# Router logits in split fp16 over four turning banks, with the low half made on VectorE and the routing passes regrouped

A Trainium2 kernel in raw Bass, reviewed for correctness before it was run.

## The reference

~~~python
import numpy as np
import jax
import jax.numpy as jnp
def _softmax(x, axis=-1):
    return jax.nn.softmax(x, axis=axis)
def _gelu(x):
    return jax.nn.gelu(x, approximate=True)
def _silu(x):
    return jax.nn.silu(x)
def _sigmoid(x):
    return jax.nn.sigmoid(x)
def _layernorm(x, axis=-1, eps=1e-05):
    m = jnp.mean(x, axis=axis, keepdims=True)
    v = jnp.var(x, axis=axis, keepdims=True)
    return (x - m) / jnp.sqrt(v + eps)
def _scatter_add(tgt, idx, src, axis=0):
    return tgt.at[idx].add(src)
def _segment_sum(src, seg, n):
    return jax.ops.segment_sum(src, seg, n)
kernel_name = 'mk_gnn_ffn_d1_gnn_r8_99539a'
def setup_inputs(seed: int=0):
    np.random.seed(seed)
    _w = jnp.asarray
    def _rec_inputs():
        import jax
        import jax.numpy as jnp
        _gk = jax.random.key(seed)
        x = -0.0002117 + 1 * jax.random.normal(jax.random.fold_in(_gk, 1), (12500, 256), jnp.float32)
        src = jax.random.randint(jax.random.fold_in(_gk, 2), (200000,), 0, 12500, jnp.int32)
        dst = jax.random.randint(jax.random.fold_in(_gk, 3), (200000,), 0, 12500, jnp.int32)
        _o = jnp.argsort(dst, stable=True)
        src = src[_o]
        dst = dst[_o]
        return (x, src, dst)
    x, src, dst = _rec_inputs()
    def _L0_gnn_setup():
        import jax, jax.numpy as jnp
        import numpy as np
        N_NODES = 12500
        N_EDGES = 400000
        IN_FEATS = 256
        OUT_FEATS = 256
        key = jax.random.key(seed)
        k1, k2, k3, k4 = jax.random.split(key, 4)
        x = jax.random.normal(k1, (N_NODES, IN_FEATS), dtype=jnp.float32)
        edge_index = jax.random.randint(k2, (2, N_EDGES), 0, N_NODES, dtype=jnp.int64)
        bound = 1.0 / np.sqrt(2 * IN_FEATS)
        W = jax.random.uniform(k3, (OUT_FEATS, 2 * IN_FEATS), minval=-bound, maxval=bound, dtype=jnp.float32)
        b = jax.random.uniform(k4, (OUT_FEATS,), minval=-bound, maxval=bound, dtype=jnp.float32)
        return {'x': x, 'edge_index': edge_index, 'W': W, 'b': b}
    _L0_gnn_all = _L0_gnn_setup()
    _L0_gnn_in = {k: v for k, v in _L0_gnn_all.items() if k in ('W', 'b')}
    del _L0_gnn_all
    def _L0_ffn_setup():
        import jax, jax.numpy as jnp
        import numpy as np
        NUM_EXPERTS = 8
        TOP_K = 2
        B, S, D = (8, 1024, 256)
        def _moe(tokens, router_w, w1, b1, w2, b2):
            N = tokens.shape[0]
            E = router_w.shape[0]
            logits = tokens.astype(jnp.float32) @ router_w.astype(jnp.float32).T
            probs = jax.nn.softmax(logits, axis=-1)
            rw, re = jax.lax.top_k(probs, TOP_K)
            if TOP_K > 1:
                rw = rw / jnp.maximum(rw.sum(-1, keepdims=True), 1e-12)
            rw = rw.astype(tokens.dtype)
            combine = jnp.zeros((N, E), tokens.dtype).at[jnp.arange(N)[:, None], re].set(rw)
            out = tokens
            for e in range(E):
                h = jax.nn.gelu(tokens @ w1[e] + b1[e], approximate=False)
                y = h @ w2[e] + b2[e]
                out = out + combine[:, e:e + 1] * y
            return out
        key = jax.random.key(seed)
        ks = jax.random.split(key, 4)
        scale = 1.0 / np.sqrt(D).astype(np.float32)
        return {'input_embeddings': jax.random.normal(ks[0], (B, S, D), jnp.float32), 'router_w': jax.random.normal(ks[1], (NUM_EXPERTS, D), jnp.float32) * scale, 'w1': jax.random.normal(ks[2], (NUM_EXPERTS, D, D), jnp.float32) * scale, 'b1': jnp.zeros((NUM_EXPERTS, D), jnp.float32), 'w2': jax.random.normal(ks[3], (NUM_EXPERTS, D, D), jnp.float32) * scale, 'b2': jnp.zeros((NUM_EXPERTS, D), jnp.float32)}
    _L0_ffn_all = _L0_ffn_setup()
    _L0_ffn_in = {k: v for k, v in _L0_ffn_all.items() if k in ('router_w', 'w1', 'b1', 'w2', 'b2')}
    del _L0_ffn_all
    return {'x': x, 'src': src, 'dst': dst, 'L0_gnn_W': _L0_gnn_in['W'], 'L0_gnn_b': _L0_gnn_in['b'], 'L0_ffn_router_w': _L0_ffn_in['router_w'], 'L0_ffn_w1': _L0_ffn_in['w1'], 'L0_ffn_b1': _L0_ffn_in['b1'], 'L0_ffn_w2': _L0_ffn_in['w2'], 'L0_ffn_b2': _L0_ffn_in['b2']}
def reference(x, src, dst, L0_gnn_W, L0_gnn_b, L0_ffn_router_w, L0_ffn_w1, L0_ffn_b1, L0_ffn_w2, L0_ffn_b2):
    import jax
    import jax.numpy as jnp
    def _L0_gnn_ref(x, edge_index, W, b):
        import jax, jax.numpy as jnp
        import numpy as np
        N_NODES = 12500
        N_EDGES = 400000
        IN_FEATS = 256
        OUT_FEATS = 256
        dst, src = (edge_index[0], edge_index[1])
        agg = jnp.zeros_like(x).at[dst].set(x[src])
        h = jnp.concatenate((x, agg), axis=-1)
        return h @ W.T + b
    def _L0_ffn_ref(input_embeddings, router_w, w1, b1, w2, b2):
        import jax, jax.numpy as jnp
        import numpy as np
        NUM_EXPERTS = 8
        TOP_K = 2
        B, S, D = (8, 1024, 256)
        def _moe(tokens, router_w, w1, b1, w2, b2):
            N = tokens.shape[0]
            E = router_w.shape[0]
            logits = tokens.astype(jnp.float32) @ router_w.astype(jnp.float32).T
            probs = jax.nn.softmax(logits, axis=-1)
            rw, re = jax.lax.top_k(probs, TOP_K)
            if TOP_K > 1:
                rw = rw / jnp.maximum(rw.sum(-1, keepdims=True), 1e-12)
            rw = rw.astype(tokens.dtype)
            combine = jnp.zeros((N, E), tokens.dtype).at[jnp.arange(N)[:, None], re].set(rw)
            out = tokens
            for e in range(E):
                h = jax.nn.gelu(tokens @ w1[e] + b1[e], approximate=False)
                y = h @ w2[e] + b2[e]
                out = out + combine[:, e:e + 1] * y
            return out
        b, s, d = input_embeddings.shape
        tokens = input_embeddings.reshape(b * s, d)
        return _moe(tokens, router_w, w1, b1, w2, b2).reshape(b, s, d)
    edge_index = jnp.stack([src, dst])
    x = x + _L0_gnn_ref(_layernorm(x, axis=-1), edge_index, L0_gnn_W, L0_gnn_b)
    x = x + _L0_ffn_ref(_layernorm(x, axis=-1)[None], L0_ffn_router_w, L0_ffn_w1, L0_ffn_b1, L0_ffn_w2, L0_ffn_b2)[0]
    return x
_drawn_inputs = setup_inputs
def setup_inputs(seed=0):
    import zlib
    import numpy as np
    out = dict(_drawn_inputs(seed))
    spreads = {'L0_ffn_b1': (0.0, 0.349), 'L0_ffn_b2': (0.0, 0.1)}
    factors = {}
    for name, (base, spread) in spreads.items():
        noise = np.random.default_rng([zlib.crc32(name.encode()), seed]).standard_normal(out[name].shape)
        drawn = base * np.exp(spread * noise) if base else spread * noise
        out[name] = jnp.asarray(drawn.astype(out[name].dtype))
    for name, factor in factors.items():
        out[name] = (out[name] * factor).astype(out[name].dtype)
    return out
~~~

## The kernel before

This version passed the check below.

Parts that the change does not touch are left out, as marked.

~~~python
import concourse.bass as bass
from concourse import mybir
from concourse.alu_op_type import AluOpType as ALU
from contextlib import ExitStack
P = 128
N = 12500
D = 256
E = 8
EDGES = 200000
T = (N + P - 1) // P
TAIL = N - (T - 1) * P
NP = T * P
CH = 125
NCH = EDGES // CH
GC = 32
NG = NCH // GC
BITS = 7
EXP0 = 16
POW0 = 4 * 6
ND = NG // 2
LAG = 2
IB = ND - LAG
PA = ND + 1
KP, KR = 100, 4
H1, H2 = 4, 25
TP = H1 * H2
assert TP >= T
KEY = 16384
B = 7
NB = T // B
G = E * (E - 1) // 2
NT = (N + G * (P - 1)) // P
AHEAD = 4
NW = (NT + AHEAD - 1) // AHEAD
EBITS = 3
ROW = D + 4
PADID = NP - 1
DEPTH = 8
BLK = 9
PAIRS = T // 2
LBANK = [2, 3, 6, 7]
PBANK = [4, 5, 0, 1, 6, 7]
RG = 28
ROUTED = [(n, min(RG, T - n)) for n in range(0, T, RG)]
PIECES = [(n, B) for n in range(0, T - B, B)] + [(91, 4), (95, 3)]
TURNED = [(n, t, min(2, first + more - t)) for n, (first, more) in enumerate(PIECES) for t in range(first, first + more, 2)]
OB = 7
SCALE = 64.0
EPS = 1e-5
def gathered(n):
    return 16 * sum(PIECES[k][1] for k in range(n % 2, n + 1, 2))
def turned(t):
    return sum(at < t for _, at, _ in TURNED)
class Count:
    def __init__(self, eng, sem):
        self.eng, self.sem, self.base, self.n = eng, sem, 0, 0
    def start(self, base):
        self.base, self.n = base, 0
    def done(self, instruction):
        instruction.then_inc(self.sem, 1)
# ... lines 61 to 63 left out
def gnn_moe(nc, x, src_cols, edge_rows, wg, bg, rw, w1, b1, w2, b2, out):
    f32, f16, bf16, i32, u16, u8 = (mybir.dt.float32, mybir.dt.float16, mybir.dt.bfloat16, mybir.dt.int32, mybir.dt.uint16,
                               mybir.dt.uint8)
    ACT = mybir.ActivationFunctionType
    AX = mybir.AxisListType
    ds = bass.ds
    SIZE = {f32: 4, i32: 4, f16: 2, bf16: 2, u16: 2}
    agg_rows = nc.dram_tensor("agg_rows", [NP + P, D], f32).ap()
    tok_rows = nc.dram_tensor("tok_rows", [NP, ROW], f32).ap()
    key_rows = nc.dram_tensor("key_rows", [NCH, 2 * CH], i32).ap()
    ctx = ExitStack()
    with ctx:
        def sb(name, shape, dt):
            return ctx.enter_context(nc.sbuf_tensor(name, shape, dt))
        def sem(name):
            return ctx.enter_context(nc.semaphore(name))
# ... lines 80 to 123 left out
        class Arena:
            def __init__(self, base, size):
                self.at, self.base, self.size = 0, base, size
            def take(self, shape, dt):
# ... lines 128 to 133 left out
                names = "abcdef"[:len(shape) - 1]
                if len(names) > 1:
                    a = a.rearrange(f"p ({' '.join(names)}) -> p {' '.join(names)}",
                                    **{k: s for k, s in zip(names, shape[1:])})
                return a
        xs = Arena(big, T * D * 4).take([P, T, D], f32)
        one = Arena(arena, arena_bytes)
        lo7 = one.take([CH, NCH], bf16)
# ... lines 142 to 154 left out
        xn = one.take([P, 2, 2, D], f32)
        xh = one.take([P, 2, 2 * D], f16)
        xl = one.take([P, 2, 2 * D], f16)
        pb = one.take([P, 2, 2 * D], f32)
        wst = one.take([P, 2, 2 * D], f32)
        wgf = wst.rearrange("p k d -> p (k d)")
        onesh = one.take([P, P], f16)
        brow = one.take([P, D], f16)
        bpart = xn[0:1, 0, :, :].rearrange("p a d -> p (a d)").bitcast(f16)[:, 0:3 * D].rearrange("p (n d) -> p n d", d=D)
        brest = pb[0:1, 0, 0:D]
        two = Arena(arena, arena_bytes)
        t32 = Arena(arena, arena_bytes).take([P, 2, B, D], f32)
        er = two.take([P, 2, B, 2 * CH], i32)
        found = two.take([P, B, CH], f32)
        wm = two.take([P, B], f32)
        wmi = two.take([P, B], i32)
        wabs = two.take([P, B], f32)
        pg = two.take([P, 2, B, D], f32)
        tT = two.take([P, 2, 2 * D], f32)
        b2t = two.take([P, E, D], f32)
        three = Arena(big, T * D * 4)
        lgc, ohc = (three.take([P, RG, E], f32) for _ in range(2))
        mx, q1, q2, m2 = (three.take([P, T], f32) for _ in range(4))
        av, bv, uu, vv, ww = (three.take([P, RG], f32) for _ in range(5))
        pidp = three.take([P, T], bf16)
        hot = three.take([P, PAIRS, G, 2], bf16)
        e2v, dv, rv, is1, is2, w2v, w1a, w2a, w1b, w2b = (three.take([P, T], f32) for _ in range(10))
        placed = three.take([P, PAIRS, G, 2], f32)
        counts = three.take([G, T], f32)
        upto = three.take([G, T], f32)
        zeros = three.take([G, T], f32)
        before_i = three.take([G, T], i32)
        part_i = three.take([G, 2, T], i32)
        base = three.take([64, T], bf16)
        gcol = three.take([G, 4], f32)
        gcol_i = three.take([G, 2], i32)
        ntb = three.take([G, 2], bf16)
# ... lines 192 to 206 left out
        xg = four.take([P, DEPTH, ROW], f32)
        xth = four.take([P, 4, 2 * P], f16)
        xtl = four.take([P, 4, 2 * P], f16)
        h32 = four.take([P, 2, 4 * P], f32)
        hh = four.take([P, 4, 4 * P], f16)
        hl = four.take([P, 4, 4 * P], f16)
        ob = four.take([P, DEPTH, D], f32)
        bank = [ctx.enter_context(nc.psum_tensor(f"bank{i}", [P, 512], f32)) for i in range(8)]
# ... lines 215 to 221 left out
        self_taken = sem("self_taken")
        std_ready, ln_ready, var_ready = sem("std_ready"), sem("ln_ready"), sem("var_ready")
        onehots_ready, onehots_used, last_ready, last_taken = (sem("onehots_ready"), sem("onehots_used"),
                                                               sem("last_ready"), sem("last_taken"))
        xn_ready, xt_ready, xh_ready, xl_ready = sem("xn_ready"), sem("xt_ready"), sem("xh_ready"), sem("xl_ready")
        rest_ready, w_high = sem("rest_ready"), sem("w_high")
        g_ready, self_added, agg_copied = sem("g_ready"), sem("self_added"), sem("agg_copied")
        brow_zeroed, bparts_ready, s_brows = sem("brow_zeroed"), sem("bparts_ready"), sem("s_brows")
        agg_stored = [sem("agg_stored0"), sem("agg_stored1")]
        s_brow = sem("s_brow")
        cid_ready, scaled = sem("cid_ready"), sem("scaled")
        er_full = [sem("er_full0"), sem("er_full1")]
        er_used, gat_ready = sem("er_used"), sem("gat_ready")
        consts3_ready = sem("consts3_ready")
        s_b2, b2_scaled = sem("s_b2"), sem("b2_scaled")
        pg_full = [sem("pg_full0"), sem("pg_full1")]
        pg_used = sem("pg_used")
        t_ready, tt_ready, ttc_ready, lg_ready = sem("t_ready"), sem("tt_ready"), sem("ttc_ready"), sem("lg_ready")
        rows_stored = [sem("rows_stored0"), sem("rows_stored1")]
        m2_ready, lexp_ready = sem("m2_ready"), sem("lexp_ready")
        meta_ready, meta_stored = sem("meta_ready"), sem("meta_stored")
        hot_ready, counts_ready, nt_ready, start_ready = (sem("hot_ready"), sem("counts_ready"), sem("nt_ready"),
                                                          sem("start_ready"))
        ends_ready, spread_ready, place_ready, tabp_ready, tab_ready = (
            sem("ends_ready"), sem("spread_ready"), sem("place_ready"), sem("tabp_ready"), sem("tab_ready"))
        on_ready, on_used, gidx_ready = sem("on_ready"), sem("on_used"), sem("gidx_ready")
        onhi_ready, onval_ready = sem("onhi_ready"), sem("onval_ready")
        xg_full = [sem(f"xg_full{i}") for i in range(DEPTH)]
        xd_ready, xth_ready, xtl_ready, h_ready, gelu_ready, hh_ready, hl_ready, y_ready = (
            sem(n) for n in ("xd_ready", "xth_ready", "xtl_ready", "h_ready", "gelu_ready", "hh_ready", "hl_ready",
                             "y_ready"))
        bias_ready, biases_ready, res_ready, oa_ready, o_ready = (
            sem(n) for n in ("bias_ready", "biases_ready", "res_ready", "oa_ready", "o_ready"))
        out_stored = [sem(f"out_stored{i}") for i in range(DEPTH)]
        block = ctx.enter_context(nc.Block())
        x_chunk = T // len(s_x)
        keys = [w2s[w][c].rearrange("p e d -> p (e d)").bitcast(i32)[0:KP, 0:KR * 2 * CH]
                for w in range(2) for c in range(2)]
# ... lines 260 to 263 left out
        def tile(i, u, d):
            return i + (u + d) // DEPTH, (u + d) % DEPTH
        def wait_tile(eng, semaphore, i, u, more):
            count = i * DEPTH + (u + more)
            if not isinstance(count, int) or count > 0:
                eng.wait_ge(semaphore, count)
        def schedule(eng, step):
            known = {}
            if eng is nc.tensor:
                for j in range(-2, NT + 2):
                    load_experts(eng, known, 0, j)
# ... lines 275 to 299 left out
        def _(sp):
            def load_x(c):
                n = x_chunk if c < len(s_x) - 1 else x_chunk - 1
                sp.dma_start(xs[:, c * x_chunk:c * x_chunk + n, :], tokens(x, c * x_chunk, n)).then_inc(s_x[c], 16)
            sp.dma_start(srcs, src_cols).then_inc(s_src, 16)
            sp.wait_ge(s_src, 16)
            sp.dma_start(bgs[:, :], bg.rearrange("(a d) -> a d", a=1).broadcast_to([P, D])).then_inc(s_small, 16)
            load_x(0)
            sp.dma_start(wgf, wg).then_inc(s_wg, 16)
            sp.dma_start(rws[:, :, :].rearrange("p a e -> p (a e)"), rw).then_inc(s_small, 16)
            sp.dma_start(b1s[:, :, :].rearrange("p a e -> p (a e)"), b1).then_inc(s_small, 16)
            for q in range(4):
# ... lines 312 to 321 left out
            sp.wait_ge(zeroed, 1)
            sp.dma_start(xs[0:TAIL, T - 1, :], x[(T - 1) * P:N, :]).then_inc(s_x[-1], 16)
            def load_weight(w, e, k):
                sp.dma_start(wst[:, k, :].rearrange("p (c f) -> p c f", c=2),
# ... lines 326 to 356 left out
            for n, (first, more) in enumerate(PIECES):
                sp.wait_ge(t_ready, first + more)
                sp.dma_start(tok_rows[first * P:(first + more) * P, 0:D].rearrange("(s p) d -> p s d", p=P),
                             t32[:, n % 2, 0:more, :]).then_inc(rows_stored[n % 2], 16)
            sp.wait_ge(meta_ready, 1)
            sp.dma_start(tok_rows[:, D:ROW].rearrange("(t p) m -> p t m", p=P), meta[:, :, :]).then_inc(meta_stored, 16)
            for k in range(DEPTH):
                sp.wait_ge(out_stored[k], 16 * len(range(k, NT, DEPTH)))
        @block.gpsimd
        def _(pool):
# ... lines 367 to 374 left out
            did.done(gp.iota(pow2[:, :].bitcast(f32), [[1, NG]], POW0 // 4, 0, allow_small_or_imprecise_dtypes=True))
            gp.memset(xs[:, T - 1, :], 0.0).then_inc(zeroed, 1)
            gp.memset(eps[:, :], EPS).then_inc(iota_ready, 1)
            gp.iota(nid[:, :], [[P, T]], 0, 1, allow_small_or_imprecise_dtypes=True).then_inc(consts_ready, 1)
# ... lines 379 to 429 left out
            for n, (first, more) in enumerate(PIECES):
                pool.wait_ge(gat_ready, (first + more - 1) // B + 1)
                if n >= 2:
                    pool.wait_ge(pg_used, n - 1)
# ... lines 434 to 440 left out
            for k in range(2):
                pool.wait_ge(rows_stored[k], 16 * len(PIECES[k::2]))
            pool.wait_ge(gidx_ready, 1)
            pool.wait_ge(meta_stored, 16)
# ... lines 445 to 453 left out
        def _(act):
# ... lines 455 to 480 left out
            def root(k):
                sc.activation(stdb[:, k, :], sqb[:, k, :], ACT.Sqrt, bias=eps[:, :], scale=1.0 / D).then_inc(std_ready, 1)
            def deviation(p, k):
                act.wait_ge(var_ready, p - PA + 1)
                sc.activation(stdb[:, k, :], mvb[:, k, :, 1], ACT.Sqrt, bias=eps[:, :]).then_inc(std_ready, 1)
            def take_self(i, k):
                sc.activation(xs[:, ds(2 * i, 2), :].rearrange("p a d -> p (a d)"), bank[2 + k][:, :], ACT.Copy,
                              scale=1.0 / SCALE).then_inc(self_taken, 1)
            def normalise(i, k):
                act.wait_ge(ln_ready, i + 1)
                for h in range(2):
                    t = 2 * i + h
                    sc.activation(xn[:, k, h, :], xs[:, ds(t, 1), :].rearrange("p a d -> p (a d)"), ACT.Identity,
                                  bias=nmr[:, ds(t, 1)], scale=rstd[:, ds(t, 1)]).then_inc(xn_ready, 1)
            def take_high(i, k, first):
                act.wait_ge(xt_ready, i + 1)
                if not first:
                    act.wait_ge(g_ready, i - 1)
                sc.activation(xh[:, k, :], bank[k][:, :], ACT.Copy).then_inc(xh_ready, 1)
            def take_low(i, k, first):
                act.wait_ge(rest_ready, i + 1)
                if not first:
                    act.wait_ge(g_ready, i - 1)
                sc.activation(xl[:, k, :], bank[7][:, :], ACT.Copy).then_inc(xl_ready, 1)
            def take_products(i, k, first):
                act.wait_ge(g_ready, i + 1)
                if not first:
                    act.wait_ge(agg_stored[k], 8 * (i - k))
                sc.activation(pb[:, k, :], bank[5 + k][:, :], ACT.Copy, scale=1.0 / SCALE).then_inc(agg_copied, 1)
            def high_weight(m, k, ws, e):
                act.wait_ge(s_wst[k], 8 * (m - k) + 16)
# ... lines 512 to 559 left out
            for d in range(4):
                act_pair(d, d % 2)
            for c in range(1, 2 * PA // x_chunk + 1):
                act.wait_ge(s_x[c], 16)
            with act.Fori(2, ND // 2) as j:
                for k in range(2):
                    act_pair(2 * j + k, k)
            act_pair(ND - 1, (ND - 1) % 2)
            for m in range(E):
                act_pair(ND + m, (ND + m) % 2, groups=False, ws=w1s, e=m)
            act.wait_ge(s_keys, 64)
            for m in range(E, 2 * E):
                act_pair(ND + m, (ND + m) % 2, groups=False, ws=w2s, e=m - E)
            for d in range(ND + 2 * E, T // 2 + LAG):
                act_pair(d, d % 2, groups=False)
            def copy_transposed(m):
                _, t, n = TURNED[m]
                act.wait_ge(tt_ready, t + n)
                if m >= 2:
                    act.wait_ge(lg_ready, m - 1)
                sc.activation(tT[:, m % 2, 0:n * D], bank[m % 2][:, 0:n * D], ACT.Copy).then_inc(ttc_ready, 1)
            m = 0
            for n, (first, more) in enumerate(PIECES):
                if n == 2:
                    act.wait_ge(s_b2, 16)
                    flat = b2t.rearrange("p e d -> p (e d)")
                    sc.activation(flat, flat, ACT.Copy, scale=SCALE).then_inc(b2_scaled, 1)
                act.wait_ge(var_ready, T // 2 - PA + n + 1)
                sc.activation(std[:, first:first + more], mv[:, first:first + more, 1], ACT.Sqrt,
                              bias=eps[:, :]).then_inc(std_ready, 1)
                act.wait_ge(ln_ready, T // 2 + n + 1)
                if n >= 2:
                    act.wait_ge(rows_stored[n % 2], 16 * (n // 2))
                for s in range(more):
                    t = first + s
                    sc.activation(t32[:, n % 2, s, :], xs[:, t, :], ACT.Identity, bias=nmr[:, t:t + 1],
                                  scale=rstd[:, t:t + 1]).then_inc(t_ready, 1)
                    if n >= 1 and s == 1:
                        copy_transposed(m)
                        m += 1
                while m + 1 < len(TURNED) and TURNED[m + 1][0] == n:
                    copy_transposed(m)
                    m += 1
            copy_transposed(m)
            act.wait_ge(m2_ready, 1)
            sc.activation(e2v, m2, ACT.Exp).then_inc(lexp_ready, 1)
            for k in range(PAIRS // OB):
                act.wait_ge(onhi_ready, k + 1)
                if k >= 2:
                    act.wait_ge(on_used, k - 1)
                sc.activation(onval[:, k % 2, 0, :, :, :].rearrange("p t j q -> p (t j q)"),
                              onhi[:, k % 2, :, :, :].rearrange("p t j q -> p (t j q)"), ACT.Copy,
                              scale=pone[:, :]).then_inc(onval_ready, 1)
            act.wait_ge(tab_ready, 1)
            act.wait_ge(b2_scaled, 1)
            def high_tokens(i, u):
                wait_tile(act, xd_ready, i, u, 1)
                wait_tile(act, h_ready, i, u, -3)
                sc.activation(xth[:, u % 4, :], bank[u % 2][:, 0:2 * P], ACT.Copy).then_inc(xth_ready, 1)
            def high_hidden(i, u):
                wait_tile(act, gelu_ready, i, u, 1)
                wait_tile(act, y_ready, i, u, -3)
                sc.activation(hh[:, u % 4, :], h32[:, u % 2, :], ACT.Copy).then_inc(hh_ready, 1)
            def gelu(i, u, e):
                wait_tile(act, h_ready, i, u, 1)
                wait_tile(act, hl_ready, i, u, -1)
                for x in range(2):
                    for f in range(2):
                        at = (2 * x + f) * P
                        last = sc.activation(h32[:, u % 2, at:at + P], bank[2 + u % 2][:, at:at + P], ACT.Gelu,
                                             bias=b1s[:, ds(e[x], 1), f], scale=1.0 / SCALE)
                last.then_inc(gelu_ready, 1)
            def first_bias(i, u, e):
                if not isinstance(i, int) or i > 0:
                    act.wait_ge(out_stored[u], 16 * i)
                sc.activation(ob[:, u, :], b2t[:, ds(e[0], 1), :].rearrange("p a d -> p (a d)"), ACT.Identity,
                              bias=xg[:, u, D + 1:D + 2], scale=xg[:, u, D + 2:D + 3]).then_inc(bias_ready, 1)
            def act_step(i, u, j, known):
                if j is None or 0 <= j - 1 < NT:
# ... lines 639 to 647 left out
        def _(pe):
# ... lines 649 to 684 left out
            def node_transposes(i, k, first):
# ... lines 686 to 688 left out
                for h in range(2):
                    for c in range(2):
                        last = mm(bank[k][:, h * D + c * P:h * D + (c + 1) * P], xn[:, k, h, c * P:(c + 1) * P],
                                  ident[:, :], start=True, stop=True)
                last.then_inc(xt_ready, 1)
            def node_rest(i, k, first=False):
                if not first:
                    pe.wait_ge(xl_ready, i)
                for h in range(2):
                    for c in range(2):
                        mm(bank[7][:, h * D + c * P:h * D + (c + 1) * P], xn[:, k, h, c * P:(c + 1) * P],
                           ident[:, :], start=(h == 0 and c == 0), stop=False)
                pe.wait_ge(xh_ready, i + 1)
                mm(bank[7][:, :], nidenth[:, :], xh[:, k, :], start=False, stop=True).then_inc(rest_ready, 1)
            def pe_pair(d, k, groups=True):
                known = isinstance(d, int)
                i = d - LAG
                if groups:
                    groups_of_chunks(d)
                if not known or 0 <= i + 1 < T // 2:
                    node_transposes(i + 1, 1 - k, known and i + 1 < 2)
                if not known or i >= 0:
                    node_linear(i, k, known and i < 2, groups)
                if not known or 0 <= i + 1 < T // 2:
                    node_rest(i + 1, 1 - k, known and i + 1 < 1)
            pe_pair(0, 0)
            pe.wait_ge(s_brows, 48)
            for d in range(1, 4):
                pe_pair(d, d % 2)
            with pe.Fori(2, ND // 2) as j:
                for k in range(2):
                    pe_pair(2 * j + k, k)
            pe_pair(ND - 1, (ND - 1) % 2)
            for d in range(ND, T // 2 + LAG):
                pe_pair(d, d % 2, groups=False)
            pe.wait_ge(consts3_ready, 10)
            def logit(m):
                n, first, more = TURNED[m]
                pe.wait_ge(ttc_ready, m + 1)
                for h in range(more):
                    t = first + h
                    to = bank[LBANK[t // RG]][:, t % RG * E:(t % RG + 1) * E]
                    for c in range(2):
                        last = mm(to, tT[:, m % 2, h * D + c * P:h * D + (c + 1) * P], rws[:, c, :],
                                  start=(c == 0), stop=(c == 1))
                last.then_inc(lg_ready, 1)
            for m, (n, first, more) in enumerate(TURNED):
                if m >= 2:
                    pe.wait_ge(ttc_ready, m - 1)
                for h in range(more):
                    t = first + h
                    pe.wait_ge(t_ready, t + 1)
                    for c in range(2):
                        last = nc.tensor.transpose(bank[m % 2][:, h * D + c * P:h * D + (c + 1) * P],
                                                   t32[:, n % 2, t - PIECES[n][0], c * P:(c + 1) * P], ident[:, :])
                    last.then_inc(tt_ready, 1)
                if m >= 1:
                    logit(m - 1)
            logit(len(TURNED) - 1)
            blocks = [(n, min(n + BLK, PAIRS)) for n in range(0, PAIRS, BLK)]
            def count(n):
                pe.wait_ge(hot_ready, n + 1)
                first, more = ROUTED[n]
                for t in range(first, first + more):
                    last = mm(bank[2][0:G, t:t + 1], hot[:, t // 2, :, t % 2], ones[:, 0:1], start=True, stop=True)
                return last
            def places_in(n, lhs, what, k):
                first, end = blocks[n]
                return mm(bank[PBANK[n]][:, 0:(end - first) * 2 * G], lhs,
                          what[:, first:end, :, :].rearrange("p t g q -> p (t g q)"), start=(k == 0), stop=(k == 1))
            for n in range(3):
                count(n)
            for n in range(4):
                places_in(n, tri, hot, 0)
            count(3).then_inc(counts_ready, 1)
            for n in range(4, 6):
                places_in(n, tri, hot, 0)
            pe.wait_ge(nt_ready, 1)
            mm(bank[2][0:G, 100:101], tri[0:G, 0:G], ntb[:, 0:1], start=True, stop=True).then_inc(start_ready, 1)
            pe.wait_ge(spread_ready, 1)
            for n in range(6):
                places_in(n, qr[:, :], spread, 1).then_inc(place_ready, 1)
            pe.wait_ge(ends_ready, 1)
            for r in range(2):
                last = mm(bank[2][0:1, P * (r + 1):P * (r + 1) + NT], steps[0:G, r:r + 1], passed_ends, start=True, stop=True)
            last.then_inc(tabp_ready, 1)
            for k in range(PAIRS // OB):
                pe.wait_ge(on_ready, k + 1)
                pe.wait_ge(onval_ready, k + 1)
                for i in range(OB):
                    for q in range(2):
                        t = 2 * (k * OB + i) + q
                        last = mm(bank[3][:, 0:2 * NT], onlo[:, k % 2, i, :, q], onval[:, k % 2, :, i, :, q],
                                  start=(t == 0), stop=(t == T - 1))
                last.then_inc(on_used, 1)
# ... lines 784 to 843 left out
        def _(dve):
# ... lines 845 to 857 left out
            def linear_weights():
# ... lines 859 to 868 left out
                ve.tensor_tensor(wgs[:, 1, :, :].rearrange("p a b -> p (a b)"), wgf,
                                 wgs[:, 0, :, :].rearrange("p a b -> p (a b)"), ALU.subtract).then_inc(wgs_ready, 1)
            def edge_keys():
                dve.wait_ge(s_edges, 64)
# ... lines 873 to 885 left out
            def layer_norm(p, k, early):
# ... lines 887 to 889 left out
                if early:
                    ve.tensor_tensor(nmr[:, of], negm[:, k, :], rstd[:, of], ALU.mult).then_inc(ln_ready, 1)
                else:
                    ve.scalar_tensor_tensor(nmr[:, of], mvb[:, k, :, 0], -1.0, rstd[:, of], ALU.mult, ALU.mult
# ... lines 894 to 966 left out
            for c in range(len(s_x)):
                dve.wait_ge(s_x[c], 16 if c < len(s_x) - 1 else 32)
            def node_step(d):
                if d + 1 < T // 2:
# ... lines 971 to 997 left out
            for b in range(NB):
# ... lines 999 to 1009 left out
                step(ve.tensor_scalar(wmi, wmi, KEY - 1, None, ALU.bitwise_and))
                ve.tensor_tensor(gat[:, of], wmi, wabs, ALU.add).then_inc(gat_ready, 1)
                for d in steps_left[2 * b + 2:2 * b + 4]:
                    node_step(d)
            def route(c):
                first, n = ROUTED[c]
                dve.wait_ge(lg_ready, turned(first + n))
                of, pairs_of = slice(first, first + n), slice(first // 2, (first + n) // 2)
                def wide(a):
                    return a[:, of].unsqueeze(2).broadcast_to([P, n, E])
                rk = rank.unsqueeze(1).broadcast_to([P, n, E])
                logit = bank[LBANK[c]][:, 0:n * E].rearrange("p (t e) -> p t e", e=E)
                lg, oh = lgc[:, 0:n, :], ohc[:, 0:n, :]
                a, b, u, v, w = (x[:, 0:n] for x in (av, bv, uu, vv, ww))
                step(ve.tensor_reduce(mx[:, of], logit, AX.X, ALU.max))
                step(ve.tensor_tensor(lg, logit, wide(mx), ALU.subtract))
                step(ve.scalar_tensor_tensor(oh, lg, 0.0, rk, ALU.is_equal, ALU.mult))
                step(ve.tensor_reduce(q1[:, of], oh, AX.X, ALU.max))
                step(ve.tensor_tensor(oh, rk, wide(q1), ALU.is_equal))
                step(ve.scalar_tensor_tensor(lg, oh, -1e30, lg, ALU.mult, ALU.add))
                step(ve.tensor_reduce(m2[:, of], lg, AX.X, ALU.max))
                step(ve.tensor_tensor(oh, lg, wide(m2), ALU.is_equal))
                step(ve.tensor_tensor(oh, oh, rk, ALU.mult))
                step(ve.tensor_reduce(q2[:, of], oh, AX.X, ALU.max))
                ve.tensor_tensor(a, q1[:, of], q2[:, of], ALU.max)
                did.done(ve.tensor_tensor(b, q1[:, of], q2[:, of], ALU.min))
                did.settle()
                ve.tensor_scalar(u, a, float(E - 1), None, ALU.add)
                ve.tensor_scalar(v, a, -1.0, float(E), ALU.mult, ALU.add)
                did.done(ve.tensor_tensor(w, a, b, ALU.subtract))
                did.settle()
                step(ve.tensor_tensor(u, u, v, ALU.mult))
                step(ve.scalar_tensor_tensor(pidp[:, of], u, 0.5, w, ALU.mult, ALU.add))
                ve.tensor_tensor(hot[:, pairs_of, :, :], iota2[:, 1:G + 1, :].unsqueeze(1).broadcast_to([P, n // 2, G, 2]),
                                 pidp[:, of].rearrange("p (t q) -> p t q", q=2).unsqueeze(2).broadcast_to([P, n // 2, G, 2]),
                                 ALU.is_equal).then_inc(hot_ready, 1)
            dve.wait_ge(self_added, T // 2 - IB)
            for n, (first, more) in enumerate(PIECES):
                of = slice(first, first + more)
                dve.wait_ge(pg_full[n % 2], gathered(n))
                for s in range(more):
                    last = ve.tensor_tensor(xs[:, first + s, :], xs[:, first + s, :], pg[:, n % 2, s, :], ALU.add)
                step(last)
                dve.sem_inc(pg_used, 1)
                for s in range(more):
                    last = ve.bn_stats(bst3[:, s, :], xs[:, first + s, :])
                step(last)
                for s in range(more):
                    last = ve.bn_aggr(mv[:, first + s, :], bst3[:, s, :])
                step(last)
                dve.sem_inc(var_ready, 1)
                dve.wait_ge(std_ready, T // 2 + n + 1)
                step(ve.reciprocal(rstd[:, of], std[:, of]))
                ve.scalar_tensor_tensor(nmr[:, of], mv[:, of, 0], -1.0, rstd[:, of], ALU.mult, ALU.mult
                                        ).then_inc(ln_ready, 1)
                if n == 5 or n == 9:
                    route(n // 4 - 1)
            route(2)
            ve.tensor_scalar(meta[:, :, 0], std[:, :], 1.0, None, ALU.add)
            ve.tensor_copy(meta[:, :, 1], mv[:, :, 0])
            ve.memset(zeros, 0.0)
            ve.memset(base, 0.0)
            ve.memset(codes, 0.0)
            for n in range(AHEAD):
                ve.memset(places.rearrange("p (k s) -> p s k", s=AHEAD)[:, n, :], float(1 << 2 * EBITS * n))
            route(3)
            dve.sem_inc(m2_ready, 1)
            ve.tensor_tensor(is1, q1, q2, ALU.is_gt)
            ve.tensor_tensor(is2, q1, q2, ALU.is_lt)
            dve.wait_ge(lexp_ready, 1)
            step(ve.tensor_scalar(dv, e2v, 1.0, SCALE, ALU.add, ALU.mult))
            ve.reciprocal(rv, dv)
            dve.wait_ge(counts_ready, 1)
            step(ve.tensor_copy(counts, bank[2][0:G, 0:T]))
            total, tiles, begin, end = (gcol[:, n:n + 1] for n in range(4))
            ve.tensor_reduce(total, counts, AX.X, ALU.add)
            did.done(ve.tensor_tensor_scan(upto, counts, zeros, 0.0, ALU.add, ALU.add))
            did.settle()
            ve.tensor_scalar(gcol_i[:, 0:1], total, float(P - 1), None, ALU.add)
            did.done(ve.tensor_tensor(before_i, upto, counts, ALU.subtract))
            did.settle()
            ve.tensor_scalar(gcol_i[:, 1:2], gcol_i[:, 0:1], 7, None, ALU.logical_shift_right)
# ... lines 1092 to 1099 left out
            ve.tensor_tensor(w1b, rv, is2, ALU.mult)
            step(ve.tensor_tensor(w2v, e2v, rv, ALU.mult))
            ve.tensor_tensor(w2a, w2v, is2, ALU.mult)
            ve.tensor_tensor(w2b, w2v, is1, ALU.mult)
# ... lines 1104 to 1112 left out
            ve.tensor_tensor(meta[:, :, 2], w1a, w2a, ALU.add)
            ve.tensor_tensor(meta[:, :, 3], w1b, w2b, ALU.add).then_inc(meta_ready, 1)
            for n, first in enumerate(range(0, PAIRS, BLK)):
                of = slice(first, min(first + BLK, PAIRS))
# ... lines 1117 to 1126 left out
            step(ve.tensor_copy(halves, half_i))
            def two(row, k):
                return row[:, 2 * OB * k:2 * OB * (k + 1)].rearrange("p (t q) -> p t q", q=2).unsqueeze(2)
            for k in range(PAIRS // OB):
# ... lines 1131 to 1151 left out
            step(ve.tensor_scalar(pad, idf, 0.0, float(PADID + 1), ALU.is_equal, ALU.mult))
            ve.scalar_tensor_tensor(gidx[:, :], idf, -1.0, pad, ALU.add, ALU.add).then_inc(gidx_ready, 1)
            def low_tokens(i, u):
                wait_tile(dve, xth_ready, i, u, 1)
# ... lines 1156 to 1158 left out
            def low_hidden(i, u):
                wait_tile(dve, hh_ready, i, u, 1)
                wait_tile(dve, y_ready, i, u, -3)
                ve.tensor_tensor(hl[:, u % 4, :], h32[:, u % 2, :], hh[:, u % 4, :], ALU.subtract).then_inc(hl_ready, 1)
            def second_bias(i, u, e):
                wait_tile(dve, bias_ready, i, u, 1)
                ve.scalar_tensor_tensor(ob[:, u, :], b2t[:, ds(e[1], 1), :].rearrange("p a d -> p (a d)"),
                                        xg[:, u, D + 3:D + 4], ob[:, u, :], ALU.mult, ALU.add).then_inc(biases_ready, 1)
            def residual(i, u):
                wait_tile(dve, biases_ready, i, u, 1)
                ve.scalar_tensor_tensor(ob[:, u, :], xg[:, u, 0:D], xg[:, u, D:D + 1], ob[:, u, :], ALU.mult, ALU.add
                                        ).then_inc(res_ready, 1)
            def first_expert(i, u):
                wait_tile(dve, y_ready, i, u, 1)
                wait_tile(dve, res_ready, i, u, 1)
                ve.scalar_tensor_tensor(ob[:, u, :], bank[4 + u % 2][:, 0:D], xg[:, u, D + 2:D + 3], ob[:, u, :],
                                        ALU.mult, ALU.add).then_inc(oa_ready, 1)
            def second_expert(i, u):
                wait_tile(dve, oa_ready, i, u, 1)
                ve.scalar_tensor_tensor(ob[:, u, :], bank[4 + u % 2][:, D:2 * D], xg[:, u, D + 3:D + 4], ob[:, u, :],
                                        ALU.mult, ALU.add).then_inc(o_ready, 1)
            dve.wait_ge(tab_ready, 1)
            dve.wait_ge(b2_scaled, 1)
# ... lines 1182 to 1196 left out
def kernel(x, src, dst, L0_gnn_W, L0_gnn_b, L0_ffn_router_w, L0_ffn_w1, L0_ffn_b1, L0_ffn_w2, L0_ffn_b2):
# ... lines 1198 to 1217 left out
    args = [nc.dram_tensor(k, v.shape, mb.dt.from_np(v.dtype), kind="ExternalInput").ap() for k, v in arrays.items()]
    out = nc.dram_tensor("out", (N, D), mb.dt.float32, kind="ExternalOutput").ap()
# ... lines 1220 to 1222 left out
~~~

## The change

The change replaces the fp32 router matmuls with three fp16 products per half: high by high, high by low and low by high, with router weights scaled by 64. ScalarE copies each transposed block to `tTh`, VectorE subtracts it from the bank to get `tTl`, and TensorE runs three blocks ahead over four banks in `TBANK`. The scale is undone in the `Exp`. VectorE also adds the gathered rows of a piece in one instruction and routes the third group inside the piece loop.

~~~diff
--- before.py
+++ after.py
@@ -38,8 +38,9 @@
 DEPTH = 8
 BLK = 9
 PAIRS = T // 2
 LBANK = [2, 3, 6, 7]
+TBANK = [0, 1, 4, 5]
 PBANK = [4, 5, 0, 1, 6, 7]
 RG = 28
 ROUTED = [(n, min(RG, T - n)) for n in range(0, T, RG)]
 PIECES = [(n, B) for n in range(0, T - B, B)] + [(91, 4), (95, 3)]
@@ -169,9 +170,12 @@
         wm = two.take([P, B], f32)
         wmi = two.take([P, B], i32)
         wabs = two.take([P, B], f32)
         pg = two.take([P, 2, B, D], f32)
-        tT = two.take([P, 2, 2 * D], f32)
+        tTh = two.take([P, 4, 2 * D], f16)
+        tTl = two.take([P, 4, 2 * D], f16)
+        rwx = two.take([P, 2, E], f32)
+        rwh = two.take([P, 2, 2, E], f16)
         b2t = two.take([P, E, D], f32)
         three = Arena(big, T * D * 4)
         lgc, ohc = (three.take([P, RG, E], f32) for _ in range(2))
         mx, q1, q2, m2 = (three.take([P, T], f32) for _ in range(4))
@@ -236,8 +240,9 @@
         s_b2, b2_scaled = sem("s_b2"), sem("b2_scaled")
         pg_full = [sem("pg_full0"), sem("pg_full1")]
         pg_used = sem("pg_used")
         t_ready, tt_ready, ttc_ready, lg_ready = sem("t_ready"), sem("tt_ready"), sem("ttc_ready"), sem("lg_ready")
+        ttl_ready, rw_ready = sem("ttl_ready"), sem("rw_ready")
         rows_stored = [sem("rows_stored0"), sem("rows_stored1")]
         m2_ready, lexp_ready = sem("m2_ready"), sem("lexp_ready")
         meta_ready, meta_stored = sem("meta_ready"), sem("meta_stored")
         hot_ready, counts_ready, nt_ready, start_ready = (sem("hot_ready"), sem("counts_ready"), sem("nt_ready"),
@@ -574,11 +579,11 @@
                 act_pair(d, d % 2, groups=False)
             def copy_transposed(m):
                 _, t, n = TURNED[m]
                 act.wait_ge(tt_ready, t + n)
-                if m >= 2:
-                    act.wait_ge(lg_ready, m - 1)
-                sc.activation(tT[:, m % 2, 0:n * D], bank[m % 2][:, 0:n * D], ACT.Copy).then_inc(ttc_ready, 1)
+                if m >= 4:
+                    act.wait_ge(lg_ready, m - 3)
+                sc.activation(tTh[:, m % 4, 0:n * D], bank[TBANK[m % 4]][:, 0:n * D], ACT.Copy).then_inc(ttc_ready, 1)
             m = 0
             for n, (first, more) in enumerate(PIECES):
                 if n == 2:
                     act.wait_ge(s_b2, 16)
@@ -601,9 +606,9 @@
                     copy_transposed(m)
                     m += 1
             copy_transposed(m)
             act.wait_ge(m2_ready, 1)
-            sc.activation(e2v, m2, ACT.Exp).then_inc(lexp_ready, 1)
+            sc.activation(e2v, m2, ACT.Exp, scale=1.0 / SCALE).then_inc(lexp_ready, 1)
             for k in range(PAIRS // OB):
                 act.wait_ge(onhi_ready, k + 1)
                 if k >= 2:
                     act.wait_ge(on_used, k - 1)
@@ -721,31 +726,39 @@
             pe_pair(ND - 1, (ND - 1) % 2)
             for d in range(ND, T // 2 + LAG):
                 pe_pair(d, d % 2, groups=False)
             pe.wait_ge(consts3_ready, 10)
-            def logit(m):
+            pe.wait_ge(rw_ready, 1)
+            def turn(m):
                 n, first, more = TURNED[m]
-                pe.wait_ge(ttc_ready, m + 1)
-                for h in range(more):
-                    t = first + h
-                    to = bank[LBANK[t // RG]][:, t % RG * E:(t % RG + 1) * E]
-                    for c in range(2):
-                        last = mm(to, tT[:, m % 2, h * D + c * P:h * D + (c + 1) * P], rws[:, c, :],
-                                  start=(c == 0), stop=(c == 1))
-                last.then_inc(lg_ready, 1)
-            for m, (n, first, more) in enumerate(TURNED):
-                if m >= 2:
-                    pe.wait_ge(ttc_ready, m - 1)
+                if m >= 4:
+                    pe.wait_ge(ttl_ready, m - 3)
                 for h in range(more):
                     t = first + h
                     pe.wait_ge(t_ready, t + 1)
                     for c in range(2):
-                        last = nc.tensor.transpose(bank[m % 2][:, h * D + c * P:h * D + (c + 1) * P],
+                        last = nc.tensor.transpose(bank[TBANK[m % 4]][:, h * D + c * P:h * D + (c + 1) * P],
                                                    t32[:, n % 2, t - PIECES[n][0], c * P:(c + 1) * P], ident[:, :])
-                    last.then_inc(tt_ready, 1)
-                if m >= 1:
-                    logit(m - 1)
-            logit(len(TURNED) - 1)
+                last.then_inc(tt_ready, 1)
+            def logit(m):
+                n, first, more = TURNED[m]
+                pe.wait_ge(ttl_ready, m + 1)
+                for h in range(more):
+                    t = first + h
+                    to = bank[LBANK[t // RG]][:, t % RG * E:(t % RG + 1) * E]
+                    k = 0
+                    for c in range(2):
+                        for a, w in ((tTh, 0), (tTh, 1), (tTl, 0)):
+                            last = mm(to, a[:, m % 4, h * D + c * P:h * D + (c + 1) * P], rwh[:, w, c, :],
+                                      start=(k == 0), stop=(k == 5))
+                            k += 1
+                last.then_inc(lg_ready, 1)
+            for m in range(len(TURNED)):
+                turn(m)
+                if m >= 3:
+                    logit(m - 3)
+            for m in range(len(TURNED) - 3, len(TURNED)):
+                logit(m)
             blocks = [(n, min(n + BLK, PAIRS)) for n in range(0, PAIRS, BLK)]
             def count(n):
                 pe.wait_ge(hot_ready, n + 1)
                 first, more = ROUTED[n]
@@ -1042,30 +1055,48 @@
                 step(ve.scalar_tensor_tensor(pidp[:, of], u, 0.5, w, ALU.mult, ALU.add))
                 ve.tensor_tensor(hot[:, pairs_of, :, :], iota2[:, 1:G + 1, :].unsqueeze(1).broadcast_to([P, n // 2, G, 2]),
                                  pidp[:, of].rearrange("p (t q) -> p t q", q=2).unsqueeze(2).broadcast_to([P, n // 2, G, 2]),
                                  ALU.is_equal).then_inc(hot_ready, 1)
+            def low_turned(upto):
+                while low_turned.done < upto:
+                    m = low_turned.done
+                    n = TURNED[m][2]
+                    dve.wait_ge(ttc_ready, m + 1)
+                    if m >= 4:
+                        dve.wait_ge(lg_ready, m - 3)
+                    ve.tensor_tensor(tTl[:, m % 4, 0:n * D], bank[TBANK[m % 4]][:, 0:n * D], tTh[:, m % 4, 0:n * D],
+                                     ALU.subtract).then_inc(ttl_ready, 1)
+                    low_turned.done += 1
+            low_turned.done = 0
+            flat = rws[:, :, :].rearrange("p c e -> p (c e)")
+            step(ve.tensor_scalar(rwx.rearrange("p c e -> p (c e)"), flat, SCALE, None, ALU.mult))
+            step(ve.tensor_copy(rwh[:, 0, :, :].rearrange("p c e -> p (c e)"), rwx.rearrange("p c e -> p (c e)")))
+            ve.tensor_tensor(rwh[:, 1, :, :], rwx, rwh[:, 0, :, :], ALU.subtract).then_inc(rw_ready, 1)
             dve.wait_ge(self_added, T // 2 - IB)
             for n, (first, more) in enumerate(PIECES):
                 of = slice(first, first + more)
                 dve.wait_ge(pg_full[n % 2], gathered(n))
-                for s in range(more):
-                    last = ve.tensor_tensor(xs[:, first + s, :], xs[:, first + s, :], pg[:, n % 2, s, :], ALU.add)
-                step(last)
+                step(ve.tensor_tensor(xs[:, of, :], xs[:, of, :], pg[:, n % 2, 0:more, :], ALU.add))
                 dve.sem_inc(pg_used, 1)
                 for s in range(more):
                     last = ve.bn_stats(bst3[:, s, :], xs[:, first + s, :])
                 step(last)
                 for s in range(more):
                     last = ve.bn_aggr(mv[:, first + s, :], bst3[:, s, :])
                 step(last)
                 dve.sem_inc(var_ready, 1)
+                if n >= 1:
+                    low_turned(turned(first) - 1)
                 dve.wait_ge(std_ready, T // 2 + n + 1)
                 step(ve.reciprocal(rstd[:, of], std[:, of]))
                 ve.scalar_tensor_tensor(nmr[:, of], mv[:, of, 0], -1.0, rstd[:, of], ALU.mult, ALU.mult
                                         ).then_inc(ln_ready, 1)
                 if n == 5 or n == 9:
                     route(n // 4 - 1)
-            route(2)
+                if n == len(PIECES) - 3:
+                    low_turned(turned(first))
+                    route(2)
+            low_turned(len(TURNED))
             ve.tensor_scalar(meta[:, :, 0], std[:, :], 1.0, None, ALU.add)
             ve.tensor_copy(meta[:, :, 1], mv[:, :, 0])
             ve.memset(zeros, 0.0)
             ve.memset(base, 0.0)
~~~

## The check

The check is the build for the chip, then a run in the instruction-level simulator with its race detector on. The run must end, and the outputs must be finite and agree with the reference within bounds. The ways it can end:

A. it passes
B. a data race: two accesses to the same memory (SBUF, PSUM or DRAM) that nothing orders, a PSUM bank conflict among them
C. a semaphore race: a wait that different increments can meet, or an increment or clear that is not ordered with a wait and can change what the wait sees
D. deadlock or hang: instructions wait on each other for ever, whether the build finds the cycle, the simulator stops, or the run times out
E. NaN or inf turns up in an output or on the way
F. wrong values: finite, but they differ from the reference by more than the check allows
G. a read of memory that was never written or still holds another tile's data, or an access out of bounds
H. the build refuses the kernel: no space, an operand or instruction that the hardware rules do not allow, or a check of the builder such as low-precision accumulation
I. the chip stops the program with an error

## The review, before the run

Sizes: T = 98 and PIECES has 15 entries (13 of 7 tiles, then 4 and 3). TURNED has 13·4 + 2 + 2 = 56 entries.

**`tt_ready`, the least trusted place.**
- Before, `last.then_inc(tt_ready, 1)` stood inside `for h in range(more)`, so it counted tiles and ended at 98.
- In `turn(m)` it stands after that loop, so it counts entries and ends at 56.
- The only visible waiter is unchanged: `_, t, n = TURNED[m]` and `act.wait_ge(tt_ready, t + n)`. That is still a tile count, and the last wait is for 98. Since 98 > 56, it can never be met.

The stop comes much earlier, in piece 0:
- ScalarE emits seven `t_ready`, then copies blocks 0, 1 and 2 in its `while` loop before piece 1. These wait for `tt_ready` 2, 4 and 6.
- TensorE runs `turn(0)` to `turn(3)`, so `tt_ready` = 4. Copies 0 and 1 go through, and `ttc_ready` = 2.
- VectorE in piece 1 calls `low_turned(turned(7) - 1)`, that is `low_turned(3)`. It does blocks 0 and 1, then waits for `ttc_ready` 3.
- TensorE does `logit(0)` with `ttl_ready` 1, then enters `turn(4)`. Its first tile is 7, so it waits for `t_ready` 8. ScalarE has given 7.
- ScalarE waits for `tt_ready` 6, which needs `turn(5)`. TensorE waits on ScalarE, and VectorE also waits on ScalarE. Nothing can move.

**The rest of the handshake, had the counts matched.**
- Bank reuse: `turn(m)` waits `ttl_ready` ≥ m−3. VectorE's read of block m−4 follows ScalarE's through `ttc_ready`, so both readers are done and never share a bank at once.
- `tTh` and `tTl` reuse: both writers wait `lg_ready` ≥ m−3, so `logit(m-4)` has finished.
- `low_turned(turned(first) - 1)` stops at block 4n−2 for the seven-tile pieces, which ScalarE copies before it needs `ln_ready` of piece n. `low_turned(53)` in the last piece also agrees.
- `route(2)` at n = 12 needs `logit(47)`, which follows `turn(50)` and so `t_ready` 90. `ln_ready` of piece 12 has already been issued, so this order adds no cycle.
- Tiles 28, 56 and 84 are multiples of 7, so no block crosses two entries of LBANK.
- `places_in` reuses banks 4, 5, 0 and 1 only after all logits, hence after `ttl_ready` 56.
- Earlier reads of bank 5 (`take_products`) precede `t_ready` in ScalarE order. Earlier users of bank 4 are hidden, but probably precede the `var_ready`, `std_ready`, `ln_ready`, `t_ready` chain.

**Memory.** From `er` to `pg`, `two` takes 31968 bytes. The new tiles add 4224 bytes over the old `tT`, so `b2t` moves to 40288 and ends at 48480. `arena_bytes` is not shown.
- `rwx` and `rwh` lie at 40160 to 40288. VectorE writes them before `dve.wait_ge(self_added, ...)`, and they may overlie a buffer of `one`. The hidden lines decide whether that buffer is still live.
- VectorE's read of `rws` also needs an earlier wait on `s_small`, which is not shown.
- These are the main ways another report could come first.

**Numerics and operands.**
- Scale 64 cancels in `scale=1.0 / SCALE`, and argmax and ties do not depend on it.
- The dropped low-by-low product is about 2^-22 relative.
- The subtraction has one PSUM input and one SBUF input, which fits the Trainium skill's PSUM page (at most one PSUM tensor input per VectorE instruction).
- Each logit group runs `start` at k = 0 and `stop` at k = 5, one group open at a time in a bank.
- The merged `xs` add has matching shapes [128, more, 256].

Chances: A 1%, B 5%, C 1%, D 88%, E 0.5%, F 1%, G 1%, H 2%, I 0.5%.

Forecast: D

## The result

The version deadlocked.

~~~text
DeadlockException: Deadlock detected!
simulate(): machine quiescent with 51 timeline(s) still parked — deadlock:
  core 0 I-209: parked on SemWait { wait: SyncWait { sync_type: semaphore, id: 158, ant_name: Some("t_ready"), wait_mode: sem_ge_imm, wait_value: Some(14), wait_reg: None }, receive_overhead_ns: 0 }
  core 0 I-22634: parked on SemWait { wait: SyncWait { sync_type: semaphore, id: 160, ant_name: Some("ttc_ready"), wait_mode: sem_ge_imm, wait_value: Some(3), wait_reg: None }, receive_overhead_ns: 7 }
  core 0 I-22636: parked on DeviceAcquire { device: Engine { engine: DVE, component: WAIT_STAGE }, role: OTHER, parts: DeviceParts { mask: 65535, mode: 0 } }
  core 0 I-22638: parked on DeviceAcquire { device: Engine { engine: DVE, component: WAIT_STAGE }, role: OTHER, parts: DeviceParts { mask: 65535, mode: 0 } }
  core 0 I-22640: parked on DeviceAcquire { device: Engine { engine: DVE, component: WAIT_STAGE }, role: OTHER, parts: DeviceParts { mask: 65535, mode: 0 } }
  core 0 I-22642: parked on DeviceAcquire { device: Engine { engine: DVE, component: WAIT_STAGE }, role: OTHER, parts: DeviceParts { mask: 65535, mode: 0 } }
  core 0 I-2640: parked on SemWait { wait: SyncWait { sync_type: semaphore, id: 159, ant_name: Some("tt_ready"), wait_mode: sem_ge_imm, wait_value: Some(6), wait_reg: None }, receive_overhead_ns: 8 }
  core 0 I-2642: parked on DeviceAcquire { device: Engine { engine: Activation, component: WAIT_STAGE }, role: OTHER, parts: DeviceParts { mask: 65535, mode: 0 } }
  core 0 I-2644: parked on DeviceAcquire { device: Engine { engine: Activation, component: WAIT_STAGE }, role: OTHER, parts: DeviceParts { mask: 65535, mode: 0 } }
  core 0 I-2645: parked on DeviceAcquire { device: Engine { engine: Activation, component: WAIT_STAGE }, role: OTHER, parts: DeviceParts { mask: 65535, mode: 0 } }
  core 0 I-2647: parked on DeviceAcquire { device: Engine { engine: Activation, component: WAIT_STAGE }, role: OTHER, parts: DeviceParts { mask: 65535, mode: 0 } }
  core 0 I-2648: parked on DeviceAcquire { device: Engine { engine: Activation, component: WAIT_STAGE }, role: OTHER, parts: DeviceParts { mask: 65535, mode: 0 } }
  core 0 I-2649: parked on DeviceAcquire { device: Engine { engine: Activation, component: WAIT_STAGE }, role: OTHER, parts: DeviceParts { mask: 65535, mode: 0 } }
  core 0 I-2650: parked on DeviceAcquire { device: Engine { engine: Activation, component: WAIT_STAGE }, role: OTHER, parts: DeviceParts { mask: 65535, mode: 0 } }
[cut]
~~~

## The repair

A later version passed the same check. Against the failing version:

~~~diff
--- before.py
+++ after.py
@@ -732,19 +732,19 @@
                 n, first, more = TURNED[m]
                 if m >= 4:
                     pe.wait_ge(ttl_ready, m - 3)
                 for h in range(more):
                     t = first + h
                     pe.wait_ge(t_ready, t + 1)
                     for c in range(2):
                         last = nc.tensor.transpose(bank[TBANK[m % 4]][:, h * D + c * P:h * D + (c + 1) * P],
                                                    t32[:, n % 2, t - PIECES[n][0], c * P:(c + 1) * P], ident[:, :])
-                last.then_inc(tt_ready, 1)
+                    last.then_inc(tt_ready, 1)
             def logit(m):
                 n, first, more = TURNED[m]
                 pe.wait_ge(ttl_ready, m + 1)
                 for h in range(more):
                     t = first + h
                     to = bank[LBANK[t // RG]][:, t % RG * E:(t % RG + 1) * E]
                     k = 0
                     for c in range(2):
                         for a, w in ((tTh, 0), (tTh, 1), (tTl, 0)):
~~~

## Why

**The fault.** The waits on `tt_ready` count tiles, but the new increments count entries of TURNED.

- The old loop ran `last.then_inc(tt_ready, 1)` inside `for h in range(more)`, once per tile, 98 in all.
- `turn(m)` runs it after that loop, once per entry. TURNED has 13·4 + 2 + 2 = 56 entries.
- The waiter stayed as it was: `_, t, n = TURNED[m]` and `act.wait_ge(tt_ready, t + n)`. This asks for a number of tiles, and the last entry asks for 98.

A wait for 98 against 56 increments could never be met. The run stops long before that, in piece 0.

**Order of events.** Piece 0 has tiles 0 to 6, in entries of 2, 2, 2 and 1 tiles.

1. ScalarE, in code order, emits seven `t_ready`. It then makes copies 0, 1 and 2, and only after them begins piece 1, where the eighth `t_ready` is.
2. TensorE runs `turn(0)` to `turn(3)`, which takes `tt_ready` to 4.
3. Copies 0 and 1 wait for 2 and 4 and go through, so `ttc_ready` is 2. Copy 2 waits for 6. This is the parked `tt_ready` with `wait_value: Some(6)`.
4. VectorE, in piece 1, calls `low_turned(turned(first) - 1)` with `turned(7)` = 4, so its limit is 3. Entries 0 and 1 pass. Entry 2 waits for `ttc_ready` 3, which is the second parked wait. The `ln_ready` increment of piece 1 stands after this call.
5. TensorE runs `logit(0)`, which needs `ttl_ready` 1 and gets it, and enters `turn(4)`. Its first tile is 7, so it waits for `t_ready` 8. By count it parks here; the printed part of the message does not show that line.

**The cycle.** `tt_ready` 6 needs the increment at the end of `turn(5)`. That stands behind TensorE's wait for `t_ready` 8 in `turn(4)`. The eighth `t_ready` stands behind ScalarE's copy 2, which is the waiter for 6. VectorE hangs on the same copy. It also withholds `ln_ready` of piece 1, which the eighth `t_ready` needs as well.

The parked `t_ready` with value 14 fits SP's `sp.wait_ge(t_ready, first + more)` for n = 1 (7 + 7). It is a bystander: it holds nothing that the three engines need to move. The `DeviceAcquire` lines are instructions queued behind the parked ones on VectorE and ScalarE.

**The repair.** One line changes: `last.then_inc(tt_ready, 1)` is indented back into the `h` loop. After `turn(0)`, `turn(1)` and `turn(2)` the count is 2, 4 and 6, exactly what copies 0, 1 and 2 ask for. After `turn(3)` it is 7, and the total is 98.

Each increment sits on the second transpose of its tile. A wait for `t + n` therefore still means that every transpose of the entry is complete. This is a cure and does not merely quiet the check: the producer again counts in the consumer's unit.

The repair touches nothing else, and the repaired version passed the same check. So the four banks of `TBANK`, the `tTh`/`tTl` split, the `ttl_ready` and `lg_ready` distances, the earlier `route(2)`, the merged add and the arena layout did not cause this failure.

Changing the ScalarE wait to `m + 1` would also match the counts (not run).

**Not settled.** The message is cut, so TensorE's parked wait is derived from the code and not read from the output.

## On a chip

A chip would hang too. The code makes the waits unsatisfiable whatever the timing, and the Trainium skill ("Debugging Trainium Hangs") names an unsatisfiable set of semaphore waits as a cause of kernel hangs, which end in an execute timeout. Only the simulator was run.

## The review in hindsight

The review named the cause and the letter. The deciding step was to compare units across the diff's edge: "so it counted tiles and ended at 98" against "so it counts entries and ends at 56", with the waiter `act.wait_ge(tt_ready, t + n)` unchanged.

It then walked piece 0 and gave two of the three semaphore waits in the printed part of the message, `tt_ready` 6 on ScalarE and `ttc_ready` 3 on VectorE. It also gave `t_ready` 8 on TensorE, which the cut message does not show.

It kept some weight on a race or a bad read, because `rwx` and `rwh` may overlie a buffer of `one` and because the wait on `s_small` is not shown. Both rest on lines left out. The passing repair leaves that code as it was, so neither fails the check.

The review did not mention SP's wait for `t_ready` 14. SP is only a bystander, so this changes nothing.

## What to carry to other kernels

When a loop body is moved into a helper or regrouped, check on which side of the inner loop each semaphore increment ends up. Write down the unit of every count (tiles, entries, pieces) for producer and consumer, including waits outside the edited lines. Compare the total of increments with the largest wait, then walk the first group, because a mismatch of units can close a cycle long before the totals run out.
